# Renaming the semaphore hand-off method of the Vector-engine ordering helper `Chain` and its call sites in binning, node and expert routing stages

A Trainium2 kernel in raw Bass, reviewed for correctness before it was run.

## The reference

~~~python
import numpy as np
import jax
import jax.numpy as jnp
def _softmax(x, axis=-1):
    return jax.nn.softmax(x, axis=axis)
def _gelu(x):
    return jax.nn.gelu(x, approximate=True)
def _silu(x):
    return jax.nn.silu(x)
def _sigmoid(x):
    return jax.nn.sigmoid(x)
def _layernorm(x, axis=-1, eps=1e-05):
    m = jnp.mean(x, axis=axis, keepdims=True)
    v = jnp.var(x, axis=axis, keepdims=True)
    return (x - m) / jnp.sqrt(v + eps)
def _scatter_add(tgt, idx, src, axis=0):
    return tgt.at[idx].add(src)
def _segment_sum(src, seg, n):
    return jax.ops.segment_sum(src, seg, n)
kernel_name = 'mk_gps_d1_gnn_r8_4cd7d1'
def setup_inputs(seed: int=0):
    np.random.seed(seed)
    _w = jnp.asarray
    def _rec_inputs():
        import jax
        import jax.numpy as jnp
        _gk = jax.random.key(seed)
        x = -0.0002117 + 1 * jax.random.normal(jax.random.fold_in(_gk, 1), (6250, 256), jnp.float32)
        _s = jax.random.randint(jax.random.fold_in(_gk, 2), (100000,), 0, 6250, jnp.int32)
        _d = jax.random.randint(jax.random.fold_in(_gk, 3), (100000,), 0, 6250, jnp.int32)
        _loop = jnp.arange(6250, dtype=jnp.int32)
        src = jnp.concatenate([_s, _d, _loop])
        dst = jnp.concatenate([_d, _s, _loop])
        _o = jnp.argsort(dst, stable=True)
        src = src[_o]
        dst = dst[_o]
        return (x, src, dst)
    x, src, dst = _rec_inputs()
    def _L0_gnn_setup():
        import jax, jax.numpy as jnp
        import numpy as np
        N_NODES = 12500
        N_EDGES = 200000
        IN_FEATS = 256
        OUT_FEATS = 64
        NHEAD = 4
        ALPHA = 0.2
        key = jax.random.key(seed)
        k1, k2, k3, k4, k5, k6 = jax.random.split(key, 6)
        stdv_w = np.sqrt(6.0 / (IN_FEATS + OUT_FEATS * NHEAD))
        stdv_a = np.sqrt(6.0 / (NHEAD + OUT_FEATS))
        return {'x': jax.random.normal(k1, (N_NODES, IN_FEATS), dtype=jnp.float32), 'W': jax.random.uniform(k2, (IN_FEATS, OUT_FEATS * NHEAD), minval=-stdv_w, maxval=stdv_w, dtype=jnp.float32), 'a_l': jax.random.uniform(k3, (1, NHEAD, OUT_FEATS), minval=-stdv_a, maxval=stdv_a, dtype=jnp.float32), 'a_r': jax.random.uniform(k4, (1, NHEAD, OUT_FEATS), minval=-stdv_a, maxval=stdv_a, dtype=jnp.float32), 'row': jax.random.randint(k5, (N_EDGES,), 0, N_NODES, dtype=jnp.int32), 'col': jax.random.randint(k6, (N_EDGES,), 0, N_NODES, dtype=jnp.int32)}
    _L0_gnn_all = _L0_gnn_setup()
    _L0_gnn_in = {k: v for k, v in _L0_gnn_all.items() if k in ('W', 'a_l', 'a_r')}
    del _L0_gnn_all
    def _L0_mix_setup():
        import jax, jax.numpy as jnp
        import numpy as np
        DIM = 256
        HEADS = 4
        DIM_HEAD = 32
        NUM_MEM = 4
        HIDDEN = HEADS * DIM_HEAD
        SCALE = DIM_HEAD ** (-0.5)
        def rmsnorm(x, g):
            n = jnp.linalg.norm(x, axis=-1, keepdims=True)
            return x / jnp.maximum(n, 1e-12) * g * x.shape[-1] ** 0.5
        key = jax.random.key(seed)
        ks = jax.random.split(key, 8)
        B, N = (4, 2048)
        return {'x': jax.random.normal(ks[0], (B, N, DIM), jnp.float32), 't': jax.random.normal(ks[1], (B,), jnp.float32), 'w_qkv': jax.random.normal(ks[2], (DIM, 3 * HIDDEN), jnp.float32) * 0.02, 'mem_kv': jax.random.normal(ks[3], (2, HEADS, DIM_HEAD, NUM_MEM), jnp.float32), 'w_out': jax.random.normal(ks[4], (HIDDEN, DIM), jnp.float32) * 0.02, 'b_out': jnp.zeros((DIM,), jnp.float32), 'g_out': jnp.ones((DIM,), jnp.float32), 'g_pre': jnp.ones((DIM,), jnp.float32)}
    _L0_mix_all = _L0_mix_setup()
    _L0_mix_in = {k: v for k, v in _L0_mix_all.items() if k in ('t', 'w_qkv', 'mem_kv', 'w_out', 'b_out', 'g_out', 'g_pre')}
    del _L0_mix_all
    def _L0_ffn_setup():
        import jax, jax.numpy as jnp
        import numpy as np
        TOP_K = 2
        LN_EPS = 1e-05
        key = jax.random.key(seed)
        ks = jax.random.split(key, 8)
        B, S, D, E, H = (16, 1024, 256, 8, 1024)
        x = jax.random.normal(ks[0], (B, S, D), dtype=jnp.float32)
        Wr = jax.random.normal(ks[1], (D, E), dtype=jnp.float32) * 0.1
        br = jnp.zeros((E,), dtype=jnp.float32)
        ln_g = jnp.ones((E, D), dtype=jnp.float32)
        ln_b = jnp.zeros((E, D), dtype=jnp.float32)
        W1 = jax.random.normal(ks[2], (E, D, H), dtype=jnp.float32) * (1.0 / np.sqrt(D))
        b1 = jnp.zeros((E, H), dtype=jnp.float32)
        W2 = jax.random.normal(ks[3], (E, H, D), dtype=jnp.float32) * (1.0 / np.sqrt(H))
        b2 = jnp.zeros((E, D), dtype=jnp.float32)
        return {'x': x, 'Wr': Wr, 'br': br, 'ln_g': ln_g, 'ln_b': ln_b, 'W1': W1, 'b1': b1, 'W2': W2, 'b2': b2}
    _L0_ffn_all = _L0_ffn_setup()
    _L0_ffn_in = {k: v for k, v in _L0_ffn_all.items() if k in ('Wr', 'br', 'ln_g', 'ln_b', 'W1', 'b1', 'W2', 'b2')}
    del _L0_ffn_all
    return {'x': x, 'src': src, 'dst': dst, 'L0_gnn_W': _L0_gnn_in['W'], 'L0_gnn_a_l': _L0_gnn_in['a_l'], 'L0_gnn_a_r': _L0_gnn_in['a_r'], 'L0_mix_t': _L0_mix_in['t'], 'L0_mix_w_qkv': _L0_mix_in['w_qkv'], 'L0_mix_mem_kv': _L0_mix_in['mem_kv'], 'L0_mix_w_out': _L0_mix_in['w_out'], 'L0_mix_b_out': _L0_mix_in['b_out'], 'L0_mix_g_out': _L0_mix_in['g_out'], 'L0_mix_g_pre': _L0_mix_in['g_pre'], 'L0_ffn_Wr': _L0_ffn_in['Wr'], 'L0_ffn_br': _L0_ffn_in['br'], 'L0_ffn_ln_g': _L0_ffn_in['ln_g'], 'L0_ffn_ln_b': _L0_ffn_in['ln_b'], 'L0_ffn_W1': _L0_ffn_in['W1'], 'L0_ffn_b1': _L0_ffn_in['b1'], 'L0_ffn_W2': _L0_ffn_in['W2'], 'L0_ffn_b2': _L0_ffn_in['b2']}
def reference(x, src, dst, L0_gnn_W, L0_gnn_a_l, L0_gnn_a_r, L0_mix_t, L0_mix_w_qkv, L0_mix_mem_kv, L0_mix_w_out, L0_mix_b_out, L0_mix_g_out, L0_mix_g_pre, L0_ffn_Wr, L0_ffn_br, L0_ffn_ln_g, L0_ffn_ln_b, L0_ffn_W1, L0_ffn_b1, L0_ffn_W2, L0_ffn_b2):
    import jax
    import jax.numpy as jnp
    def _L0_gnn_ref(x, W, a_l, a_r, row, col):
        import jax, jax.numpy as jnp
        import numpy as np
        N_NODES = 12500
        N_EDGES = 200000
        IN_FEATS = 256
        OUT_FEATS = 64
        NHEAD = 4
        ALPHA = 0.2
        n = x.shape[0]
        h = (x @ W).reshape(n, NHEAD, OUT_FEATS)
        h = jnp.where(jnp.isnan(h), 0.0, h)
        h_l = (a_l * h).sum(-1)
        h_r = (a_r * h).sum(-1)
        e = h_l[row] + h_r[col]
        e = jnp.where(e > 0, e, ALPHA * e)
        m = jax.ops.segment_max(e, row, num_segments=n)
        m = jnp.where(jnp.isfinite(m), m, 0.0)
        ex = jnp.exp(e - m[row])
        denom = jax.ops.segment_sum(ex, row, num_segments=n)
        att = ex / (denom[row] + 1e-16)
        msg = att[:, :, None] * h[col]
        out = jax.ops.segment_sum(msg, row, num_segments=n)
        return out.reshape(n, NHEAD * OUT_FEATS)
    def _L0_mix_ref(x, t, w_qkv, mem_kv, w_out, b_out, g_out, g_pre):
        import jax, jax.numpy as jnp
        import numpy as np
        DIM = 256
        HEADS = 4
        DIM_HEAD = 32
        NUM_MEM = 4
        HIDDEN = HEADS * DIM_HEAD
        SCALE = DIM_HEAD ** (-0.5)
        def rmsnorm(x, g):
            n = jnp.linalg.norm(x, axis=-1, keepdims=True)
            return x / jnp.maximum(n, 1e-12) * g * x.shape[-1] ** 0.5
        b, n, c = x.shape
        xn = rmsnorm(x, g_pre)
        qkv = xn @ w_qkv
        q, k, v = jnp.split(qkv, 3, axis=-1)
        def to_heads(z):
            return z.reshape(b, n, HEADS, DIM_HEAD).transpose(0, 2, 3, 1)
        q, k, v = map(to_heads, (q, k, v))
        mk = jnp.broadcast_to(mem_kv[0], (b, HEADS, DIM_HEAD, NUM_MEM))
        mv = jnp.broadcast_to(mem_kv[1], (b, HEADS, DIM_HEAD, NUM_MEM))
        k = jnp.concatenate([mk, k], axis=-1)
        v = jnp.concatenate([mv, v], axis=-1)
        q = jax.nn.softmax(q, axis=-2) * SCALE
        k = jax.nn.softmax(k, axis=-1)
        context = jnp.einsum('bhdn,bhen->bhde', k, v)
        out = jnp.einsum('bhde,bhdn->bhen', context, q)
        out = out.transpose(0, 3, 1, 2).reshape(b, n, HIDDEN)
        out = rmsnorm(out @ w_out + b_out, g_out)
        return out + x
    def _L0_ffn_ref(x, Wr, br, ln_g, ln_b, W1, b1, W2, b2):
        import jax, jax.numpy as jnp
        import numpy as np
        TOP_K = 2
        LN_EPS = 1e-05
        B, S, D = x.shape
        N = B * S
        xt = x.reshape(N, D)
        logits = xt @ Wr + br
        probs = jax.nn.softmax(logits, axis=-1)
        top_p, top_idx = jax.lax.top_k(probs, TOP_K)
        weights = top_p / top_p.sum(axis=-1, keepdims=True)
        mu = xt.mean(axis=-1, keepdims=True)
        var = ((xt - mu) ** 2).mean(axis=-1, keepdims=True)
        xn = (xt - mu) * jax.lax.rsqrt(var + LN_EPS)
        xe = xn[None, :, :] * ln_g[:, None, :] + ln_b[:, None, :]
        h = jax.nn.gelu(jnp.einsum('end,edh->enh', xe, W1) + b1[:, None, :], approximate=False)
        y = jnp.einsum('enh,ehd->end', h, W2) + b2[:, None, :]
        y_tok = jnp.transpose(y, (1, 0, 2))
        sel = jnp.take_along_axis(y_tok, top_idx[:, :, None], axis=1)
        out = (weights[:, :, None] * sel).sum(axis=1)
        return out.reshape(B, S, D)
    xn = _layernorm(x, axis=-1)
    x = x + _L0_gnn_ref(xn, L0_gnn_W, L0_gnn_a_l, L0_gnn_a_r, src, dst) + _L0_mix_ref(xn[None], L0_mix_t, L0_mix_w_qkv, L0_mix_mem_kv, L0_mix_w_out, L0_mix_b_out, L0_mix_g_out, L0_mix_g_pre)[0]
    x = x + _L0_ffn_ref(_layernorm(x, axis=-1)[None], L0_ffn_Wr, L0_ffn_br, L0_ffn_ln_g, L0_ffn_ln_b, L0_ffn_W1, L0_ffn_b1, L0_ffn_W2, L0_ffn_b2)[0]
    return x
_drawn_inputs = setup_inputs
def setup_inputs(seed=0):
    import zlib
    import numpy as np
    out = dict(_drawn_inputs(seed))
    spreads = {'L0_mix_b_out': (0.0, 0.1),
     'L0_mix_g_out': (1.0, 0.2),
     'L0_mix_g_pre': (1.0, 0.6),
     'L0_ffn_br': (0.0, 0.1),
     'L0_ffn_ln_g': (1.0, 0.2),
     'L0_ffn_ln_b': (0.0, 0.347),
     'L0_ffn_b1': (0.0, 0.331),
     'L0_ffn_b2': (0.0, 0.1)}
    factors = {'L0_mix_w_qkv': 8.0, 'L0_mix_mem_kv': 8.0, 'L0_mix_w_out': 8.0}
    for name, (base, spread) in spreads.items():
        noise = np.random.default_rng([zlib.crc32(name.encode()), seed]).standard_normal(out[name].shape)
        drawn = base * np.exp(spread * noise) if base else spread * noise
        out[name] = jnp.asarray(drawn.astype(out[name].dtype))
    for name, factor in factors.items():
        out[name] = (out[name] * factor).astype(out[name].dtype)
    return out
~~~

## The kernel before

This version passed the check below.

Parts that the change does not touch are left out, as marked.

~~~python
import concourse.bass as bass
from concourse import mybir
from contextlib import ExitStack
FP32 = mybir.dt.float32
BF16 = mybir.dt.bfloat16
I32 = mybir.dt.int32
ALU = mybir.AluOpType
ACT = mybir.ActivationFunctionType
AX = mybir.AxisListType.X
class Chain:
    def __init__(self, engine, sem):
        self.engine, self.sem, self.base, self.k, self.closed = engine, sem, 0, 0, True
    def turn(self, i, per):
        if self.closed:
            self.start, self.closed = self.base, False
        self.at, self.k, self.per = i * per + self.start, 0, per
        return self
    def straight(self):
        self.start = self.at = self.base
        self.k, self.per, self.closed = 0, None, False
        return self
    def link(self, instruction):
        self.k += 1
        instruction.then_inc(self.sem, 1)
        self.engine.wait_ge(self.sem, self.at + self.k)
    def signal(self, instruction, sem, count):
        instruction.then_inc(sem, 1)
        self.engine.wait_ge(sem, count)
    def done(self, turns):
        assert self.per in (None, self.k), (self.k, self.per)
        self.base, self.closed = self.start + turns * self.k, True
def first_then_rest(engine, turns, body):
# ... lines 33 to 35 left out
def gps_layer_kernel(nc, x, src, dst, gnn_w, gnn_al, gnn_ar, mix_wqkv, mix_mem, mix_wout, mix_bout,
                     mix_gout, mix_gpre, wr, br, ln_g, ln_b, w1, b1, w2, b2, out):
    P = 128
    N, D = x.shape
    E = src.shape[0]
    NT = (N + P - 1) // P
    LAST = N - (NT - 1) * P
    HEADS, HD = gnn_al.shape[1], gnn_al.shape[2]
    HP = HD + 1
    KC = D // P
    EP = 125
    EC = E // EP
    assert EP * EC == E
    GT = 4
    G = GT * P
    UN = 4
    NG = (E + NT * (G - 1)) // G
    TURNS = (NG + UN - 1) // UN
    NG = TURNS * UN
    assert TURNS <= P
    NSLOT = NG * G
    COLBITS = 13
    assert NT * P <= 1 << COLBITS
    PADCOL = NT * P - 1
    PADREC = (P << COLBITS) + PADCOL
    TW = HEADS * HP + 6
    SK = 10
    STURNS = EC // SK
    assert SK * STURNS == EC
    MH, MD, MM = mix_mem.shape[1], mix_mem.shape[2], mix_mem.shape[3]
    HID = MH * MD
    QW = 3 * HID
    NE, FH = w1.shape[0], w1.shape[2]
    FC = FH // P
    FT = 4
    BIG = 1e30
    LN_EPS = 1e-5
    slots = nc.dram_tensor("slots", [NSLOT, 1], I32).ap()
    table = nc.dram_tensor("table", [NT * P, TW], FP32).ap()
    top = ExitStack()
    def sem(name):
        return top.enter_context(nc.semaphore(name))
    def sb(stack, name, shape, dt=FP32):
        return stack.enter_context(nc.sbuf_tensor(name, shape, dt))
    def pb(stack, name, shape, dt=FP32):
        return stack.enter_context(nc.psum_tensor(name, shape, dt))
    with top:
        X = sb(top, "X", [P, NT, D])
# ... lines 84 to 96 left out
def binning_and_nodes(nc, v):
    P, N, D, E, NT, LAST, HEADS, HD, HP, KC = (v[k] for k in ("P", "N", "D", "E", "NT", "LAST", "HEADS", "HD", "HP", "KC"))
    EP, EC, G, NG, NSLOT, COLBITS, PADREC, SK, STURNS, TW = (v[k] for k in ("EP", "EC", "G", "NG", "NSLOT", "COLBITS", "PADREC", "SK", "STURNS", "TW"))
    MH, MD, MM, HID, QW, BIG, LN_EPS = (v[k] for k in ("MH", "MD", "MM", "HID", "QW", "BIG", "LN_EPS"))
# ... lines 101 to 103 left out
    LG = G.bit_length() - 1
    PAIR = MM
    with ExitStack() as s:
# ... lines 107 to 130 left out
        with ExitStack() as s2:
# ... lines 132 to 152 left out
            def _(pool):
                pool.memset(padrec[:], PADREC).then_inc(sc, 1)
                pool.iota(iota_row[:], pattern=[[1, P]], base=0, channel_multiplier=0, allow_small_or_imprecise_dtypes=True).then_inc(sc, 1)
                pool.iota(iota_i[:], pattern=[[0, 1]], base=0, channel_multiplier=1).then_inc(sc, 1)
                pool.iota(giota[:], pattern=[[1, NG]], base=0, channel_multiplier=0, allow_small_or_imprecise_dtypes=True).then_inc(sc, 1)
                pool.memset(ones[:], 1.0).then_inc(sc, 1)
                pool.memset(zeros[:], 0.0).then_inc(sc, 1)
                pool.memset(X[:, NT - 1, :], 0.0).then_inc(sc, 1)
            @block.vector
            def _(dve):
# ... lines 163 to 183 left out
                c.done(NT)
                dve.nop().then_inc(sdv, 1)
                dve.wait_ge(spe, 1)
                c.straight()
                c.link(dve.tensor_scalar(groups_i[:], ps_total[:, 0:NT], float(G - 1), None, ALU.add))
                c.link(dve.tensor_single_scalar(groups_i[:], groups_i[:], LG, ALU.logical_shift_right))
                c.link(dve.tensor_copy(groups_f[:], groups_i[:]))
                c.link(dve.tensor_tensor_scan(start_row[:], groups_f[:], zeros[:], 0.0, ALU.add, ALU.add))
                c.link(dve.tensor_tensor(start_row[:], start_row[:], groups_f[:], ALU.subtract))
                c.link(dve.scalar_tensor_tensor(before[:], start_row[0:EP, :], float(G), ps_before[:, 0:NT], ALU.mult, ALU.add))
                c.link(dve.tensor_scalar(col_i[:], ps_col[0:NT, 0:1], float(G - 1), None, ALU.add))
                c.link(dve.tensor_single_scalar(col_i[:], col_i[:], LG, ALU.logical_shift_right))
                c.signal(dve.tensor_copy(col_f[:], col_i[:]), sdv, 2)
                dve.wait_ge(spe, 2)
                c.link(dve.tensor_copy(start_col[:], ps_col[0:NT, 1:2]))
                c.done(1)
                c.straight()
                c.signal(dve.tensor_scalar(reached[:], giota[:], start_col[:], None, ALU.is_ge), sdv, 3)
                c.done(1)
                with dve.Fori(0, NT) as b:
                    c.turn(b, 4)
                    c.link(dve.tensor_scalar(mask, bin_f, iota_row[0:EP, bass.ds(b, 1)], None, ALU.is_equal))
                    c.link(dve.tensor_tensor_scan(scan, mask, mask, before[:, bass.ds(b, 1)], ALU.add, ALU.max))
                    c.link(dve.tensor_tensor(part, scan, mask, ALU.mult))
                    c.link(dve.tensor_tensor(rank, rank, part, ALU.add))
# ... lines 209 to 215 left out
            def _(pe):
                pe.wait_ge(sdv, 1)
                pe.matmul(ps_before[:, 0:NT], tri[0:EP, 0:EP], counts[:], start=True, stop=True)
                pe.matmul(ps_total[:, 0:NT], ones[0:EP, :], counts[:], start=True, stop=True)
                pe.matmul(ps_col[0:NT, 0:1], counts[:], ones[0:EP, 0:1], start=True, stop=True).then_inc(spe, 1)
                pe.wait_ge(sdv, 2)
                pe.matmul(ps_col[0:NT, 1:2], tri[0:NT, 0:NT], col_f[:], start=True, stop=True).then_inc(spe, 1)
                pe.wait_ge(sdv, 3)
                pe.matmul(ps_block[0:1, 0:NG], ones[0:NT, 0:1], reached[:], start=True, stop=True).then_inc(spe, 1)
        nodes(nc, {**v, **locals()})
def nodes(nc, v):
    P, N, D, E, NT, LAST, HEADS, HD, HP, KC = (v[k] for k in ("P", "N", "D", "E", "NT", "LAST", "HEADS", "HD", "HP", "KC"))
    EP, EC, G, NG, NSLOT, COLBITS, PADREC, SK, STURNS, TW = (v[k] for k in ("EP", "EC", "G", "NG", "NSLOT", "COLBITS", "PADREC", "SK", "STURNS", "TW"))
    MH, MD, MM, HID, QW, BIG, LN_EPS = (v[k] for k in ("MH", "MD", "MM", "HID", "QW", "BIG", "LN_EPS"))
    X, ident, identb, iota_row, iota_i, iota_p, ones, hl, acc = (v[k] for k in ("X", "ident", "identb", "iota_row", "iota_i", "iota_p", "ones", "hl", "acc"))
    sem, sb, pb, slots, table, records, qkv = (v[k] for k in ("sem", "sb", "pb", "slots", "table", "records", "qkv"))
    GW = HEADS * HD
    with ExitStack() as s:
# ... lines 234 to 296 left out
        S = {n: sem(n) for n in names}
# ... lines 298 to 329 left out
        def _(act):
# ... lines 331 to 344 left out
            with nc.allow_non_contiguous_dma(reason="a column of scales"):
                act.dma_start(gpre, v["mix_gpre"].rearrange("(k p) -> p k", p=P)).then_inc(ld, 16)
            act.wait_ge(S["moments_done"], 1)
            act.activation(sig, rstd, ACT.Sqrt).then_inc(S["sigma_ready"], 1)
            act.activation(rms, var, ACT.Sqrt).then_inc(S["sigma_ready"], 1)
            def store_row(i, u):
                act.wait_ge(S[f"row_ready{u}"], i + 1)
                act.dma_start(table_rows[:, bass.ds(i * 2 + u, 1), :].rearrange("p a c -> p (a c)"),
                              row_tile[:, u, :, :].rearrange("p h c -> p (h c)")).then_inc(S[f"rows_stored{u}"], 16)
            def tile(i, u):
                t = i * 2 + u
# ... lines 356 to 368 left out
            def pair(i):
                tile(i, 0)
                tile(i, 1)
            act.wait_ge(S["normed"], 1)
            first_then_rest(act, NT // 2, pair)
            tile(NT // 2, 0)
            store_row(NT // 2, 0)
            act.wait_ge(S["q_shifted"], 1)
            act.activation(qkv[:, :, 0:HID], qkv[:, :, 0:HID], ACT.Exp).then_inc(S["q_exp"], 1)
            act.wait_ge(S["k_shifted"], 1)
            act.activation(mem_e, mem_k, ACT.Exp, bias=kmax[:, 1:2]).then_inc(S["mem_ready"], 1)
            def ktile_exp(i, u):
                t = i * 2 + u
                if not isinstance(i, int) or i > 0:
                    act.wait_ge(S["k_used"], t - 1)
                act.activation(ktile[:, u, :], qkv[:, bass.ds(t, 1), HID:2 * HID].rearrange("p a c -> p (a c)"), ACT.Exp).then_inc(S["k_exp"], 1)
            def kpair(i):
                ktile_exp(i, 0)
# ... lines 387 to 389 left out
            def mix_tile(i, u):
# ... lines 391 to 396 left out
                act.activation(junk, ps_g[u][:, 0:D], ACT.Square, accum_out=n2[:, bass.ds(t, 1)]).then_inc(S["act_chain"], 1)
                act.activation(qkv[:, bass.ds(t, 1), HID:HID + D].rearrange("p a c -> p (a c)"), ps_g[u][:, 0:D], ACT.Copy).then_inc(S["mix_kept"], 1)
                act.wait_ge(S["act_chain"], t + 1)
            def mix_pair(i):
# ... lines 401 to 405 left out
            act.activation(n2, n2, ACT.Sqrt).then_inc(S["mix_sigma"], 1)
            act.wait_ge(S["split_ready"], 1)
            with nc.allow_non_contiguous_dma(reason="24 bytes of each row"):
                act.dma_start(table[:, HEADS * HP:TW].rearrange("(t p) c -> p t c", p=P),
# ... lines 410 to 414 left out
        def _(dve):
# ... lines 416 to 420 left out
            c.straight()
            c.link(dve.tensor_tensor(mean, stats[:, :, 1], stats[:, :, 4], ALU.add))
            c.link(dve.tensor_tensor(var, stats[:, :, 1], stats[:, :, 4], ALU.subtract))
            c.link(dve.tensor_tensor(rms, stats[:, :, 2], stats[:, :, 5], ALU.add))
            c.link(dve.tensor_scalar(mean, mean, 0.5, None, ALU.mult))
            c.link(dve.scalar_tensor_tensor(var, var, 0.25, var, ALU.mult, ALU.mult))
            c.link(dve.scalar_tensor_tensor(var, rms, 1.0 / D, var, ALU.mult, ALU.add))
            c.signal(dve.tensor_scalar(rstd, var, LN_EPS, None, ALU.add), S["moments_done"], 1)
            dve.wait_ge(S["sigma_ready"], 2)
            c.link(dve.reciprocal(rstd, sig))
            c.done(1)
            c.straight()
            c.link(dve.tensor_tensor(rms, rms, rstd, ALU.mult))
            c.link(dve.tensor_scalar(rms, rms, float(D) ** 0.5, 1e-12, ALU.mult, ALU.max))
            c.link(dve.reciprocal(rms, rms))
            c.link(dve.tensor_scalar(rms, rms, float(D) ** 0.5, None, ALU.mult))
# ... lines 437 to 442 left out
            for h in range(MH):
                ins = dve.tensor_scalar(blockm[:, h * MD:(h + 1) * MD], p5.to_broadcast([P, MD]), float(h), MD ** -0.5, ALU.is_equal, ALU.mult)
            c.link(ins)
            c.link(dve.tensor_scalar(padneg, iota_p[:], float(LAST), -BIG, ALU.is_ge, ALU.mult))
            c.done(1)
            def tile(i, u):
                t = i * 2 + u
                later = not isinstance(i, int) or i > 0
                tt = bass.ds(t, 1)
                c.turn(t, 6)
                if later:
                    dve.wait_ge(S["transposed"], t - 1)
                c.signal(dve.tensor_scalar(xn[:, u, :], X[:, tt, :].rearrange("p a c -> p (a c)"), mean[:, tt], rstd[:, tt], ALU.subtract, ALU.mult), S["normed"], t + 1)
                c.link(dve.tensor_tensor(X[:, tt, :].rearrange("p a c -> p (a c)"), X[:, tt, :].rearrange("p a c -> p (a c)"), xn[:, u, :], ALU.add))
                if later:
                    dve.wait_ge(S[f"rows_stored{u}"], 16 * i)
                c.link(dve.memset(row_tile[:, u, :, 0:HD], 0.0))
                dve.wait_ge(S["h_copied"], t + 1)
                c.link(dve.tensor_tensor(nanmask, h_raw[:, u, :], ps_g[u][:, 0:GW], ALU.is_equal))
                dve.sem_inc(S["mask_made"], 1)
                c.signal(dve.copy_predicated(row_tile[:, u, :, 0:HD], nanmask.bitcast(I32).rearrange("p (h c) -> p h c", h=HEADS),
                                           ps_g[u][:, 0:GW].rearrange("p (h c) -> p h c", h=HEADS)), S["heads_kept"], t + 1)
                for n in range(2):
                    ins = dve.tensor_tensor(prod[:, n * GW:(n + 1) * GW].rearrange("p (h c) -> p h c", h=HEADS), row_tile[:, u, :, 0:HD],
                                            a_both[:, n * GW:(n + 1) * GW].rearrange("p (h c) -> p h c", h=HEADS), ALU.mult)
                    c.link(ins)
                dve.tensor_reduce(hl[:, tt, :].rearrange("p a h -> p (a h)"), prod[:, GW:2 * GW].rearrange("p (h c) -> p h c", h=HEADS), AX, ALU.add)
                c.link(dve.tensor_reduce(hr[:, bass.ds(t * HEADS, HEADS)], prod[:, 0:GW].rearrange("p (h c) -> p h c", h=HEADS), AX, ALU.add))
                c.signal(dve.tensor_scalar(row_tile[:, u, :, HD], hr[:, bass.ds(t * HEADS, HEADS)], 1.0, None, ALU.mult), S[f"row_ready{u}"], i + 1)
            def pair(i):
                tile(i, 0)
                tile(i, 1)
            first_then_rest(dve, NT // 2, pair)
            tile(NT // 2, 0)
            c.done(NT)
            dve.wait_ge(S["qkv_kept"], NT)
            c.straight()
            q = qkv[:, :, 0:HID].rearrange("p t (h d) -> p t h d", h=MH)
            def per_head(a):
                return a.rearrange("p (t h) -> p t h", h=MH).unsqueeze(3).broadcast_to([P, NT, MH, MD])
            c.link(dve.tensor_reduce(qstat.rearrange("p (t h) -> p t h", h=MH), q, AX, ALU.max))
            c.signal(dve.tensor_tensor(q, q, per_head(qstat), ALU.subtract), S["q_shifted"], 1)
            k_all = qkv[:, :, HID:2 * HID]
            c.link(dve.tensor_scalar(k_all[:, NT - 1, :], k_all[:, NT - 1, :], padneg, None, ALU.add))
            c.signal(dve.tensor_reduce(kcol, k_all.rearrange("p t c -> p c t"), AX, ALU.max), S["k_column"], 1)
            dve.wait_ge(S["k_column_t"], 1)
            c.link(dve.tensor_reduce(kmax[:, 0:1], ps_m[:, 0:P], AX, ALU.max))
            c.link(dve.tensor_reduce(kmax[:, 1:2], mem_k, AX, ALU.max))
            c.link(dve.tensor_tensor(kmax[:, 0:1], kmax[:, 0:1], kmax[:, 1:2], ALU.max))
            c.link(dve.tensor_scalar(kmax[:, 1:2], kmax[:, 0:1], -1.0, None, ALU.mult))
            c.signal(dve.tensor_scalar(kdiag, ident[:], kmax[:, 0:1], None, ALU.mult), S["k_diag"], 1)
            dve.wait_ge(S["k_row"], 1)
            c.link(dve.tensor_copy(krow, ps_m[:, P:2 * P]))
            c.signal(dve.tensor_tensor(k_all, k_all, krow.unsqueeze(1).broadcast_to([P, NT, HID]), ALU.subtract), S["k_shifted"], 1)
            dve.wait_ge(S["q_exp"], 1)
            c.link(dve.tensor_reduce(qsum.rearrange("p (t h) -> p t h", h=MH), q, AX, ALU.add))
            c.link(dve.reciprocal(qsum, qsum))
            dve.wait_ge(S["mem_t"], 1)
            dve.memset(memvt[:, HID:HID + 1], 1.0)
            dve.tensor_copy(memkt[0:MM, :], ps_m[0:MM, 256:256 + HID])
            c.signal(dve.tensor_copy(memvt[0:MM, 0:HID], ps_m[0:MM, 384:384 + HID]), S["mem_t_kept"], 1)
            parts = split.rearrange("p (t c) -> p t c", t=NT).bitcast(BF16)
            hr3 = hr.rearrange("p (t h) -> p t h", h=HEADS)
            res3 = res.rearrange("p (t h) -> p t h", h=HEADS)
            c.link(dve.tensor_copy(parts[:, :, 0:4], hr3))
            c.link(dve.tensor_tensor(res3, hr3, parts[:, :, 0:4], ALU.subtract))
            c.link(dve.tensor_copy(parts[:, :, 4:8], res3))
            c.link(dve.tensor_tensor(res3, res3, parts[:, :, 4:8], ALU.subtract))
            c.signal(dve.tensor_copy(parts[:, :, 8:12], res3), S["split_ready"], 1)
            dve.wait_ge(S["context"], 1)
            c.link(dve.reciprocal(ctx_r, ps_c[:, HID:HID + 1]))
            c.signal(dve.scalar_tensor_tensor(ctx_n, ps_c[:, 0:HID], ctx_r, blockm, ALU.mult, ALU.mult), S["context_n"], 1)
            c.done(1)
            c.straight()
            dve.wait_ge(S["context_t"], 1)
            c.signal(dve.tensor_copy(ctx_t, ps_m[:, 0:P]), S["context_t_kept"], 1)
            dve.wait_ge(S["wc_done"], 1)
            c.signal(dve.tensor_copy(wc, ps_m[:, 0:D]), S["wc_kept"], 1)
            def q_tile(i, u):
                t = i * 2 + u
                if not isinstance(i, int) or i > 0:
                    dve.wait_ge(S["q_t"], t - 1)
                sums = qsum[:, bass.ds(t * MH, MH)].unsqueeze(2).broadcast_to([P, MH, MD])
                dve.tensor_tensor(qs[:, u, :].rearrange("p (h d) -> p h d", h=MH),
                                  qkv[:, bass.ds(t, 1), 0:HID].rearrange("p a (h d) -> p (a h) d", h=MH), sums, ALU.mult).then_inc(S["q_scaled"], 1)
            def q_pair(i):
                q_tile(i, 0)
# ... lines 530 to 532 left out
            dve.wait_ge(S["mix_sigma"], 1)
            c.link(dve.tensor_scalar(n2, n2, 1e-12, None, ALU.max))
            c.link(dve.reciprocal(n2, n2))
            c.done(1)
            with dve.Fori(0, NT) as t:
                c.turn(t, 2)
                y = qkv[:, bass.ds(t, 1), HID:HID + D].rearrange("p a c -> p (a c)")
                xt = X[:, bass.ds(t, 1), :].rearrange("p a c -> p (a c)")
                c.link(dve.scalar_tensor_tensor(y, y, n2[:, bass.ds(t, 1)], gout, ALU.mult, ALU.mult))
# ... lines 542 to 544 left out
        def _(pe):
            def transposes(t, u):
                pe.wait_ge(S["normed"], t + 1)
                for k in range(KC):
                    ins = pe.transpose(ps_t[u][:, k, :], xn[:, u, k * P:(k + 1) * P], ident[:])
# ... lines 550 to 568 left out
            tile(NT // 2, 0)
            pe.wait_ge(S["k_column"], 1)
            pe.transpose(ps_m[:, 0:P], kcol, ident[:]).then_inc(S["k_column_t"], 1)
            pe.wait_ge(S["k_diag"], 1)
            pe.matmul(ps_m[:, P:2 * P], ones[:], kdiag, start=True, stop=True).then_inc(S["k_row"], 1)
            pe.wait_ge(S["mem_ready"], 1)
            pe.transpose(ps_m[0:MM, 256:256 + P], mem_e, ident[:])
            pe.transpose(ps_m[0:MM, 384:384 + P], mem_v, ident[:]).then_inc(S["mem_t"], 1)
            pe.wait_ge(S["mem_t_kept"], 1)
            pe.matmul(ps_c[:, 0:HID + 1], memkt[0:MM, :], memvt[0:MM, :], start=True, stop=False)
            def context(i, u):
# ... lines 580 to 588 left out
            pe.nop().then_inc(S["context"], 1)
            pe.wait_ge(S["context_n"], 1)
            pe.transpose(ps_m[:, 0:P], ctx_n, ident[:]).then_inc(S["context_t"], 1)
            pe.wait_ge(S["context_t_kept"], 1)
            pe.matmul(ps_m[:, 0:D], ctx_t, wout, start=True, stop=True).then_inc(S["wc_done"], 1)
            pe.wait_ge(S["wc_kept"], 1)
            def mix_tile(i, u):
                t = i * 2 + u
# ... lines 597 to 599 left out
                pe.wait_ge(S["q_scaled"], t + 1)
                pe.transpose(ps_t[u][:, 0, :], qs[:, u, :], ident[:]).then_inc(S["q_t"], 1)
                pe.wait_ge(S["q_t_kept"], t + 1)
                pe.matmul(ps_g[u][:, 0:D], qt[:, u, :], wc, start=True, stop=False)
# ... lines 604 to 609 left out
def attention(nc, v):
    P, N, D, NT, HEADS, HD, HP, G, GT, NG, UN, TURNS, COLBITS, TW, BIG = (v[k] for k in (
# ... lines 612 to 615 left out
    TILES = UN * GT
    MAIN = TURNS // 16 * 16
    with ExitStack() as s:
# ... lines 619 to 672 left out
        with ExitStack() as s2:
# ... lines 674 to 694 left out
            S = {n: sem(n) for n in names}
# ... lines 696 to 726 left out
            def _(act):
# ... lines 728 to 738 left out
                def step(i, u):
# ... lines 740 to 746 left out
                    heads = rows[:, u, :, 0:HEADS * HP].rearrange("p k (h c) -> p k h c", h=HEADS)
                    act.activation(heads[:, :, :, HD], logit[:], ACT.Exp).then_inc(S["exp_made"], 1)
                    if exists(g + 2):
                        turn_logits(g + 2, u)
                turns(act, step)
            @block.vector
            def _(dve):
# ... lines 754 to 759 left out
                def edge_mask(i, u):
                    g = i * UN + u
                    wait(dve, "summed", g - 1)
                    rank = rank_e[:, bass.ds(i, 1), u * GT:(u + 1) * GT].rearrange("p a k -> p (a k)").unsqueeze(2).broadcast_to([P, GT, P])
                    dve.tensor_tensor(in_row[:, u % 2, :, :], iota_row[:].unsqueeze(1).broadcast_to([P, GT, P]), rank, ALU.is_equal).then_inc(S["in_row_made"], 1)
                def accumulate(g, u, b):
                    a = acc[:, bass.ds(b, 1), :].rearrange("p a c -> p (a c)")
                    a4 = acc[:, bass.ds(b, 1), :].rearrange("p a (h c) -> p (a h) c", h=HEADS)
                    wait(dve, "scale_made", g + 1)
                    wait(dve, "acc_added", g)
                    dve.tensor_tensor(a4, a4, scale[:, u % 2, :].unsqueeze(2).broadcast_to([P, HEADS, HP]), ALU.mult).then_inc(S["acc_scaled"], 1)
                    wait(dve, "acc_scaled", g + 1)
                    wait(dve, "summed", g + 1)
# ... lines 773 to 777 left out
                def step(i, u):
# ... lines 779 to 789 left out
                    wait(dve, "masked", g + 1)
                    dve.tensor_reduce(largest[:], ps_max[:], AX, ALU.max).then_inc(S["largest_found"], 1)
                    dve.tensor_scalar(row_side[:, u % 2, 0:HEADS], left, 1.0, None, ALU.mult)
                    wait(dve, "largest_found", g + 1)
                    c.link(dve.tensor_tensor(bound[:], largest[:], left, ALU.add))
                    c.link(dve.scalar_tensor_tensor(bound[:], bound[:], 0.2, bound[:], ALU.mult, ALU.max))
                    dve.tensor_tensor(new, bound[:], so_far, ALU.max).then_inc(S["row_side_made"], 1)
                    wait(dve, "row_side_made", g + 1)
                    wait(dve, "scale_made", g - 1)
                    dve.tensor_tensor(delta[:, u % 2, :], so_far, new, ALU.subtract).then_inc(S["delta_made"], 1)
                    wait(dve, "delta_made", g + 1)
                    c.link(dve.tensor_scalar(so_far, new, 1.0, None, ALU.mult))
# ... lines 802 to 809 left out
                    c.link(dve.scalar_tensor_tensor(logit[:], logit[:], 0.2, logit[:], ALU.mult, ALU.max))
                    dve.tensor_tensor(logit[:], logit[:], edge[:, :, HEADS:2 * HEADS], ALU.subtract).then_inc(S["logit_made"], 1)
                    if exists(g + 1):
                        edge_mask(i + (u + 1) // UN, (u + 1) % UN)
                    wait(dve, "exp_made", g + 1)
                    dve.tensor_tensor(heads[:, :, :, 0:HD], heads[:, :, :, 0:HD],
                                      heads[:, :, :, HD:HP].broadcast_to([P, GT, HEADS, HD]), ALU.mult).then_inc(S["messages_made"], 1)
                    if u == UN - 1:
                        blocks[-1] = b
# ... lines 819 to 876 left out
def experts(nc, v):
    P, N, D, NT, LAST, KC, NE, FH, FC, LN_EPS = (v[k] for k in ("P", "N", "D", "NT", "LAST", "KC", "NE", "FH", "FC", "LN_EPS"))
# ... lines 879 to 881 left out
    SG = 256
    ST = SG // P
    EG = (2 * NT * P + NE * (SG - 1)) // SG
    EG += EG % 2
    in_slots = nc.dram_tensor("in_slots", [EG * SG, D], FP32).ap()
    out_slots = nc.dram_tensor("out_slots", [EG * SG, D], FP32).ap()
    with ExitStack() as s:
# ... lines 889 to 895 left out
        with ExitStack() as s2:
# ... lines 897 to 921 left out
            S = {n: sem(n) for n in names}
            block = s2.enter_context(nc.Block())
            FILL = 14 * P
# ... lines 925 to 949 left out
            def _(act):
                def sigma(n):
                    act.wait_ge(S["f_moments"], n)
                    act.activation(sig[:], tmp[:], ACT.Sqrt).then_inc(S["f_sigma"], 1)
                sigma(1)
                def tile(i, u):
# ... lines 956 to 965 left out
                sigma(2)
                act.wait_ge(S["logits_shifted"], 1)
                act.activation(prob[:], prob[:], ACT.Exp).then_inc(S["prob_made"], 1)
            @block.vector
            def _(dve):
                c = Chain(dve, S["f_chain"])
                def moments(mean, rstd, n):
                    c.link(dve.tensor_tensor(mean, stats[:, :, 1], stats[:, :, 4], ALU.add))
                    c.link(dve.tensor_tensor(rstd, stats[:, :, 1], stats[:, :, 4], ALU.subtract))
                    c.link(dve.tensor_tensor(tmp[:], stats[:, :, 2], stats[:, :, 5], ALU.add))
                    c.link(dve.tensor_scalar(mean, mean, 0.5, None, ALU.mult))
                    c.link(dve.scalar_tensor_tensor(rstd, rstd, 0.25, rstd, ALU.mult, ALU.mult))
                    c.link(dve.scalar_tensor_tensor(tmp[:], tmp[:], 1.0 / D, rstd, ALU.mult, ALU.add))
                    c.signal(dve.tensor_scalar(tmp[:], tmp[:], LN_EPS, None, ALU.add), S["f_moments"], n)
                    dve.wait_ge(S["f_sigma"], n)
                    c.link(dve.reciprocal(rstd, sig[:]))
                with dve.Fori(0, NT) as t:
                    c.turn(t, 1)
                    c.link(dve.bn_stats(stats[:, bass.ds(t, 1), :].rearrange("p a c -> p (a c)"), X[:, bass.ds(t, 1), :].rearrange("p a c -> p (a c)")))
                c.done(NT)
                c.straight()
                moments(mean1[:], rstd1[:], 1)
                c.link(dve.tensor_scalar(tri[:], iota_row[:], iota_p[:], None, ALU.is_gt))
                c.done(1)
                def tile(i, u):
                    t = i * 2 + u
                    later = not isinstance(i, int) or i > 0
                    tt = bass.ds(t, 1)
                    if later:
                        dve.wait_ge(S["u_turned"], t - 1)
                    c.turn(t, 1)
                    c.signal(dve.tensor_scalar(u_tile[:, u, :], X[:, tt, :].rearrange("p a c -> p (a c)"), mean1[:, tt], rstd1[:, tt],
                                               ALU.subtract, ALU.mult), S["u_made"], t + 1)
                    c.link(dve.bn_stats(stats[:, tt, :].rearrange("p a c -> p (a c)"), u_tile[:, u, :]))
                    dve.wait_ge(S["logits_done"], t + 1)
                    dve.tensor_scalar(prob[:, tt, :].rearrange("p a c -> p (a c)"), ps_l[u][:, 0:NE], 1.0, None, ALU.mult).then_inc(S["logits_kept"], 1)
                def pair(i):
                    tile(i, 0)
# ... lines 1004 to 1008 left out
                c.straight()
                moments(mean2[:], rstd2[:], 2)
                def each(a):
                    return a.unsqueeze(2).broadcast_to([P, NT, NE])
                orders = order[:].unsqueeze(1).broadcast_to([P, NT, NE])
                c.link(dve.tensor_reduce(red[:], prob[:], AX, ALU.max))
                c.signal(dve.tensor_tensor(prob[:], prob[:], each(red[:]), ALU.subtract), S["logits_shifted"], 1)
                dve.wait_ge(S["prob_made"], 1)
                dve.wait_ge(S["zeroed"], 4)
                def choose(values, chosen, top):
                    c.link(dve.tensor_reduce(top, values, AX, ALU.max))
                    c.link(dve.tensor_tensor(chosen, values, each(top), ALU.is_equal))
                    c.link(dve.tensor_tensor(chosen, chosen, orders, ALU.mult))
                    c.link(dve.tensor_reduce(red[:], chosen, AX, ALU.max))
                    c.link(dve.tensor_tensor(chosen, each(red[:]), orders, ALU.is_equal))
                choose(prob[:], sel[:], weight[:, :, 0])
                c.link(dve.scalar_tensor_tensor(rest[:], sel[:], -2.0, prob[:], ALU.mult, ALU.add))
                choose(rest[:], sel2[:], weight[:, :, 1])
                c.link(dve.tensor_tensor(red[:], weight[:, :, 0], weight[:, :, 1], ALU.add))
                c.link(dve.reciprocal(red[:], red[:]))
                c.link(dve.tensor_tensor(weight[:], weight[:], red[:].unsqueeze(2).broadcast_to([P, NT, 2]), ALU.mult))
                c.link(dve.tensor_tensor(rest[:], sel[:], sel2[:], ALU.add))
                c.signal(dve.tensor_reduce(count[:], rest[:].rearrange("p t e -> p e t"), AX, ALU.add), S["counted"], 1)
                dve.wait_ge(S["count_summed"], 1)
                c.link(dve.tensor_scalar(groups_i[:], ps_s[:, 16:16 + NE], float(SG - 1), None, ALU.add))
                c.link(dve.tensor_single_scalar(groups_i[:], groups_i[:], SG.bit_length() - 1, ALU.logical_shift_right))
                c.link(dve.tensor_copy(groups_f[:], groups_i[:]))
                c.link(dve.tensor_tensor_scan(start[:], groups_f[:], zero8[:], 0.0, ALU.add, ALU.add))
                c.link(dve.tensor_tensor(start[:], start[:], groups_f[:], ALU.subtract))
                c.link(dve.scalar_tensor_tensor(before[:], start[:], float(SG), ps_s[:, 0:NE], ALU.mult, ALU.add))
                for e in range(NE):
                    ins = dve.tensor_tensor_scan(pos[:, :, e], rest[:, :, e], rest[:, :, e], before[:, e:e + 1], ALU.add, ALU.max)
                c.link(ins)
                for n, chosen in enumerate((sel, sel2)):
                    c.link(dve.tensor_tensor(chosen[:], chosen[:], pos[:], ALU.mult))
                    c.link(dve.tensor_reduce(slot_of[:, :, n], chosen[:], AX, ALU.add))
                c.link(dve.tensor_scalar(slot_of[:], slot_of[:], -1.0, None, ALU.add))
                c.link(dve.tensor_tensor(reached[:], gno[:], start[0:1, :].unsqueeze(1).broadcast_to([1, EG, NE]), ALU.is_ge))
                c.link(dve.tensor_reduce(expert_f[:], reached[:], AX, ALU.add))
                c.link(dve.tensor_scalar(expert_of[:], expert_f[:], -1.0, None, ALU.add))
                dve.wait_ge(S["weights_turned"], 1)
# ... lines 1050 to 1053 left out
            def _(pe):
                pe.wait_ge(S["f_loaded"], 96)
                for n in range(2):
                    pe.transpose(ps_w[:, n * NE * KC:(n + 1) * NE * KC], gb_rows[:, n, :], ident[0:NE * KC, 0:NE * KC])
                pe.transpose(ps_w[:, 128:128 + NE * FC], b1_rows[:], ident[0:NE * FC, 0:NE * FC]).then_inc(S["weights_turned"], 1)
                def tile(i, u):
                    t = i * 2 + u
# ... lines 1061 to 1074 left out
                tile(NT // 2, 0)
                pe.wait_ge(S["counted"], 1)
                pe.matmul(ps_s[:, 0:NE], tri[:], count[:], start=True, stop=True)
                pe.matmul(ps_s[:, 16:16 + NE], ones[:], count[:], start=True, stop=True).then_inc(S["count_summed"], 1)
        with ExitStack() as s2:
            u_tile = sb(s2, "d_u", [P, 2, D])
            v_tile = sb(s2, "d_v", [P, 2, D])
            slot_tile = sb(s2, "d_slot", [P, 2, 2], I32)
            S = {n: sem(n) for n in ("d_normed", "d_ready", "d_taken", "dispatched0", "dispatched1")}
            block = s2.enter_context(nc.Block())
            @block.vector
            def _(dve):
                def tile(i, u):
# ... lines 1088 to 1091 left out
                    dve.tensor_scalar(u_tile[:, u, :], X[:, tt, :].rearrange("p a c -> p (a c)"), mean1[:, tt], rstd1[:, tt],
                                      ALU.subtract, ALU.mult).then_inc(S["d_normed"], 1)
                    if not isinstance(i, int) or i > 0:
                        dve.wait_ge(S[f"dispatched{u}"], i * 32)
                    dve.tensor_scalar(slot_tile[:, u, :], slot_of[:, tt, :].rearrange("p a c -> p (a c)"), 1.0, None, ALU.mult)
                    dve.wait_ge(S["d_normed"], t + 1)
                    dve.tensor_scalar(v_tile[:, u, :], u_tile[:, u, :], mean2[:, tt], rstd2[:, tt], ALU.subtract, ALU.mult).then_inc(S["d_ready"], 1)
                def pair(i):
                    tile(i, 0)
# ... lines 1101 to 1117 left out
        with ExitStack() as s2:
# ... lines 1119 to 1127 left out
            S = {n: sem(n) for n in ("w1_in0", "w1_in1", "w2_in0", "w2_in1", "slots_in0", "slots_in1", "sp_passed", "x_turned", "xt_made", "hidden_done",
# ... lines 1129 to 1224 left out
        with ExitStack() as s2:
            CB = 4
# ... lines 1227 to 1229 left out
            S = {n: sem(n) for n in ["c_chain", "c_taken", "combined", "c_ready", "stored"] + [f"c_staged{u}" for u in range(CB)] + [f"c_in{u}" for u in range(CB)]}
            block = s2.enter_context(nc.Block())
            TURNS = NT // CB
# ... lines 1233 to 1278 left out
_INS = ["x", "src", "dst", "L0_gnn_W", "L0_gnn_a_l", "L0_gnn_a_r", "L0_mix_w_qkv", "L0_mix_mem_kv", "L0_mix_w_out", "L0_mix_b_out",
        "L0_mix_g_out", "L0_mix_g_pre", "L0_ffn_Wr", "L0_ffn_br", "L0_ffn_ln_g", "L0_ffn_ln_b", "L0_ffn_W1", "L0_ffn_b1", "L0_ffn_W2",
        "L0_ffn_b2"]
_OUTS = [((6250, 256), "float32")]
def kernel(**inputs):
# ... lines 1284 to 1289 left out
    for name in _INS:
        a = _np.ascontiguousarray(inputs[name])
        arrays[f"in_{name}_dram"] = a
        args.append(nc.dram_tensor(f"in_{name}_dram", a.shape, _mybir.dt.from_np(a.dtype), kind="ExternalInput").ap())
    for i, (shape, dtype) in enumerate(_OUTS):
        dt = _mybir.dt.from_np(_np.dtype(dtype))
        args.append(nc.dram_tensor(f"out_{i}_dram", shape, dt, kind="ExternalOutput").ap())
# ... lines 1297 to 1300 left out
~~~

## The change

The helper `Chain` orders consecutive Vector-engine instructions through one private semaphore with `link`. A second method marks an instruction whose result another engine consumes: it increments a named semaphore and makes the Vector engine wait on it too. The change calls that method `publish` instead of `signal`, so that its name says the result is made visible outside the chain. The emitted instructions are meant to stay the same.

~~~diff
--- before.py
+++ after.py
@@ -22,9 +22,9 @@
     def link(self, instruction):
         self.k += 1
         instruction.then_inc(self.sem, 1)
         self.engine.wait_ge(self.sem, self.at + self.k)
-    def signal(self, instruction, sem, count):
+    def publish(self, instruction, sem, count):
         instruction.then_inc(sem, 1)
         self.engine.wait_ge(sem, count)
     def done(self, turns):
         assert self.per in (None, self.k), (self.k, self.per)
@@ -192,14 +192,14 @@
                 c.link(dve.tensor_tensor(start_row[:], start_row[:], groups_f[:], ALU.subtract))
                 c.link(dve.scalar_tensor_tensor(before[:], start_row[0:EP, :], float(G), ps_before[:, 0:NT], ALU.mult, ALU.add))
                 c.link(dve.tensor_scalar(col_i[:], ps_col[0:NT, 0:1], float(G - 1), None, ALU.add))
                 c.link(dve.tensor_single_scalar(col_i[:], col_i[:], LG, ALU.logical_shift_right))
-                c.signal(dve.tensor_copy(col_f[:], col_i[:]), sdv, 2)
+                c.publish(dve.tensor_copy(col_f[:], col_i[:]), sdv, 2)
                 dve.wait_ge(spe, 2)
                 c.link(dve.tensor_copy(start_col[:], ps_col[0:NT, 1:2]))
                 c.done(1)
                 c.straight()
-                c.signal(dve.tensor_scalar(reached[:], giota[:], start_col[:], None, ALU.is_ge), sdv, 3)
+                c.publish(dve.tensor_scalar(reached[:], giota[:], start_col[:], None, ALU.is_ge), sdv, 3)
                 c.done(1)
                 with dve.Fori(0, NT) as b:
                     c.turn(b, 4)
                     c.link(dve.tensor_scalar(mask, bin_f, iota_row[0:EP, bass.ds(b, 1)], None, ALU.is_equal))
@@ -424,9 +424,9 @@
             c.link(dve.tensor_tensor(rms, stats[:, :, 2], stats[:, :, 5], ALU.add))
             c.link(dve.tensor_scalar(mean, mean, 0.5, None, ALU.mult))
             c.link(dve.scalar_tensor_tensor(var, var, 0.25, var, ALU.mult, ALU.mult))
             c.link(dve.scalar_tensor_tensor(var, rms, 1.0 / D, var, ALU.mult, ALU.add))
-            c.signal(dve.tensor_scalar(rstd, var, LN_EPS, None, ALU.add), S["moments_done"], 1)
+            c.publish(dve.tensor_scalar(rstd, var, LN_EPS, None, ALU.add), S["moments_done"], 1)
             dve.wait_ge(S["sigma_ready"], 2)
             c.link(dve.reciprocal(rstd, sig))
             c.done(1)
             c.straight()
@@ -451,25 +451,25 @@
                 tt = bass.ds(t, 1)
                 c.turn(t, 6)
                 if later:
                     dve.wait_ge(S["transposed"], t - 1)
-                c.signal(dve.tensor_scalar(xn[:, u, :], X[:, tt, :].rearrange("p a c -> p (a c)"), mean[:, tt], rstd[:, tt], ALU.subtract, ALU.mult), S["normed"], t + 1)
+                c.publish(dve.tensor_scalar(xn[:, u, :], X[:, tt, :].rearrange("p a c -> p (a c)"), mean[:, tt], rstd[:, tt], ALU.subtract, ALU.mult), S["normed"], t + 1)
                 c.link(dve.tensor_tensor(X[:, tt, :].rearrange("p a c -> p (a c)"), X[:, tt, :].rearrange("p a c -> p (a c)"), xn[:, u, :], ALU.add))
                 if later:
                     dve.wait_ge(S[f"rows_stored{u}"], 16 * i)
                 c.link(dve.memset(row_tile[:, u, :, 0:HD], 0.0))
                 dve.wait_ge(S["h_copied"], t + 1)
                 c.link(dve.tensor_tensor(nanmask, h_raw[:, u, :], ps_g[u][:, 0:GW], ALU.is_equal))
                 dve.sem_inc(S["mask_made"], 1)
-                c.signal(dve.copy_predicated(row_tile[:, u, :, 0:HD], nanmask.bitcast(I32).rearrange("p (h c) -> p h c", h=HEADS),
+                c.publish(dve.copy_predicated(row_tile[:, u, :, 0:HD], nanmask.bitcast(I32).rearrange("p (h c) -> p h c", h=HEADS),
                                            ps_g[u][:, 0:GW].rearrange("p (h c) -> p h c", h=HEADS)), S["heads_kept"], t + 1)
                 for n in range(2):
                     ins = dve.tensor_tensor(prod[:, n * GW:(n + 1) * GW].rearrange("p (h c) -> p h c", h=HEADS), row_tile[:, u, :, 0:HD],
                                             a_both[:, n * GW:(n + 1) * GW].rearrange("p (h c) -> p h c", h=HEADS), ALU.mult)
                     c.link(ins)
                 dve.tensor_reduce(hl[:, tt, :].rearrange("p a h -> p (a h)"), prod[:, GW:2 * GW].rearrange("p (h c) -> p h c", h=HEADS), AX, ALU.add)
                 c.link(dve.tensor_reduce(hr[:, bass.ds(t * HEADS, HEADS)], prod[:, 0:GW].rearrange("p (h c) -> p h c", h=HEADS), AX, ALU.add))
-                c.signal(dve.tensor_scalar(row_tile[:, u, :, HD], hr[:, bass.ds(t * HEADS, HEADS)], 1.0, None, ALU.mult), S[f"row_ready{u}"], i + 1)
+                c.publish(dve.tensor_scalar(row_tile[:, u, :, HD], hr[:, bass.ds(t * HEADS, HEADS)], 1.0, None, ALU.mult), S[f"row_ready{u}"], i + 1)
             def pair(i):
                 tile(i, 0)
                 tile(i, 1)
             first_then_rest(dve, NT // 2, pair)
@@ -480,45 +480,45 @@
             q = qkv[:, :, 0:HID].rearrange("p t (h d) -> p t h d", h=MH)
             def per_head(a):
                 return a.rearrange("p (t h) -> p t h", h=MH).unsqueeze(3).broadcast_to([P, NT, MH, MD])
             c.link(dve.tensor_reduce(qstat.rearrange("p (t h) -> p t h", h=MH), q, AX, ALU.max))
-            c.signal(dve.tensor_tensor(q, q, per_head(qstat), ALU.subtract), S["q_shifted"], 1)
+            c.publish(dve.tensor_tensor(q, q, per_head(qstat), ALU.subtract), S["q_shifted"], 1)
             k_all = qkv[:, :, HID:2 * HID]
             c.link(dve.tensor_scalar(k_all[:, NT - 1, :], k_all[:, NT - 1, :], padneg, None, ALU.add))
-            c.signal(dve.tensor_reduce(kcol, k_all.rearrange("p t c -> p c t"), AX, ALU.max), S["k_column"], 1)
+            c.publish(dve.tensor_reduce(kcol, k_all.rearrange("p t c -> p c t"), AX, ALU.max), S["k_column"], 1)
             dve.wait_ge(S["k_column_t"], 1)
             c.link(dve.tensor_reduce(kmax[:, 0:1], ps_m[:, 0:P], AX, ALU.max))
             c.link(dve.tensor_reduce(kmax[:, 1:2], mem_k, AX, ALU.max))
             c.link(dve.tensor_tensor(kmax[:, 0:1], kmax[:, 0:1], kmax[:, 1:2], ALU.max))
             c.link(dve.tensor_scalar(kmax[:, 1:2], kmax[:, 0:1], -1.0, None, ALU.mult))
-            c.signal(dve.tensor_scalar(kdiag, ident[:], kmax[:, 0:1], None, ALU.mult), S["k_diag"], 1)
+            c.publish(dve.tensor_scalar(kdiag, ident[:], kmax[:, 0:1], None, ALU.mult), S["k_diag"], 1)
             dve.wait_ge(S["k_row"], 1)
             c.link(dve.tensor_copy(krow, ps_m[:, P:2 * P]))
-            c.signal(dve.tensor_tensor(k_all, k_all, krow.unsqueeze(1).broadcast_to([P, NT, HID]), ALU.subtract), S["k_shifted"], 1)
+            c.publish(dve.tensor_tensor(k_all, k_all, krow.unsqueeze(1).broadcast_to([P, NT, HID]), ALU.subtract), S["k_shifted"], 1)
             dve.wait_ge(S["q_exp"], 1)
             c.link(dve.tensor_reduce(qsum.rearrange("p (t h) -> p t h", h=MH), q, AX, ALU.add))
             c.link(dve.reciprocal(qsum, qsum))
             dve.wait_ge(S["mem_t"], 1)
             dve.memset(memvt[:, HID:HID + 1], 1.0)
             dve.tensor_copy(memkt[0:MM, :], ps_m[0:MM, 256:256 + HID])
-            c.signal(dve.tensor_copy(memvt[0:MM, 0:HID], ps_m[0:MM, 384:384 + HID]), S["mem_t_kept"], 1)
+            c.publish(dve.tensor_copy(memvt[0:MM, 0:HID], ps_m[0:MM, 384:384 + HID]), S["mem_t_kept"], 1)
             parts = split.rearrange("p (t c) -> p t c", t=NT).bitcast(BF16)
             hr3 = hr.rearrange("p (t h) -> p t h", h=HEADS)
             res3 = res.rearrange("p (t h) -> p t h", h=HEADS)
             c.link(dve.tensor_copy(parts[:, :, 0:4], hr3))
             c.link(dve.tensor_tensor(res3, hr3, parts[:, :, 0:4], ALU.subtract))
             c.link(dve.tensor_copy(parts[:, :, 4:8], res3))
             c.link(dve.tensor_tensor(res3, res3, parts[:, :, 4:8], ALU.subtract))
-            c.signal(dve.tensor_copy(parts[:, :, 8:12], res3), S["split_ready"], 1)
+            c.publish(dve.tensor_copy(parts[:, :, 8:12], res3), S["split_ready"], 1)
             dve.wait_ge(S["context"], 1)
             c.link(dve.reciprocal(ctx_r, ps_c[:, HID:HID + 1]))
-            c.signal(dve.scalar_tensor_tensor(ctx_n, ps_c[:, 0:HID], ctx_r, blockm, ALU.mult, ALU.mult), S["context_n"], 1)
+            c.publish(dve.scalar_tensor_tensor(ctx_n, ps_c[:, 0:HID], ctx_r, blockm, ALU.mult, ALU.mult), S["context_n"], 1)
             c.done(1)
             c.straight()
             dve.wait_ge(S["context_t"], 1)
-            c.signal(dve.tensor_copy(ctx_t, ps_m[:, 0:P]), S["context_t_kept"], 1)
+            c.publish(dve.tensor_copy(ctx_t, ps_m[:, 0:P]), S["context_t_kept"], 1)
             dve.wait_ge(S["wc_done"], 1)
-            c.signal(dve.tensor_copy(wc, ps_m[:, 0:D]), S["wc_kept"], 1)
+            c.publish(dve.tensor_copy(wc, ps_m[:, 0:D]), S["wc_kept"], 1)
             def q_tile(i, u):
                 t = i * 2 + u
                 if not isinstance(i, int) or i > 0:
                     dve.wait_ge(S["q_t"], t - 1)
@@ -975,9 +975,9 @@
                     c.link(dve.tensor_tensor(tmp[:], stats[:, :, 2], stats[:, :, 5], ALU.add))
                     c.link(dve.tensor_scalar(mean, mean, 0.5, None, ALU.mult))
                     c.link(dve.scalar_tensor_tensor(rstd, rstd, 0.25, rstd, ALU.mult, ALU.mult))
                     c.link(dve.scalar_tensor_tensor(tmp[:], tmp[:], 1.0 / D, rstd, ALU.mult, ALU.add))
-                    c.signal(dve.tensor_scalar(tmp[:], tmp[:], LN_EPS, None, ALU.add), S["f_moments"], n)
+                    c.publish(dve.tensor_scalar(tmp[:], tmp[:], LN_EPS, None, ALU.add), S["f_moments"], n)
                     dve.wait_ge(S["f_sigma"], n)
                     c.link(dve.reciprocal(rstd, sig[:]))
                 with dve.Fori(0, NT) as t:
                     c.turn(t, 1)
@@ -993,9 +993,9 @@
                     tt = bass.ds(t, 1)
                     if later:
                         dve.wait_ge(S["u_turned"], t - 1)
                     c.turn(t, 1)
-                    c.signal(dve.tensor_scalar(u_tile[:, u, :], X[:, tt, :].rearrange("p a c -> p (a c)"), mean1[:, tt], rstd1[:, tt],
+                    c.publish(dve.tensor_scalar(u_tile[:, u, :], X[:, tt, :].rearrange("p a c -> p (a c)"), mean1[:, tt], rstd1[:, tt],
                                                ALU.subtract, ALU.mult), S["u_made"], t + 1)
                     c.link(dve.bn_stats(stats[:, tt, :].rearrange("p a c -> p (a c)"), u_tile[:, u, :]))
                     dve.wait_ge(S["logits_done"], t + 1)
                     dve.tensor_scalar(prob[:, tt, :].rearrange("p a c -> p (a c)"), ps_l[u][:, 0:NE], 1.0, None, ALU.mult).then_inc(S["logits_kept"], 1)
@@ -1011,9 +1011,9 @@
                 def each(a):
                     return a.unsqueeze(2).broadcast_to([P, NT, NE])
                 orders = order[:].unsqueeze(1).broadcast_to([P, NT, NE])
                 c.link(dve.tensor_reduce(red[:], prob[:], AX, ALU.max))
-                c.signal(dve.tensor_tensor(prob[:], prob[:], each(red[:]), ALU.subtract), S["logits_shifted"], 1)
+                c.publish(dve.tensor_tensor(prob[:], prob[:], each(red[:]), ALU.subtract), S["logits_shifted"], 1)
                 dve.wait_ge(S["prob_made"], 1)
                 dve.wait_ge(S["zeroed"], 4)
                 def choose(values, chosen, top):
                     c.link(dve.tensor_reduce(top, values, AX, ALU.max))
@@ -1027,9 +1027,9 @@
                 c.link(dve.tensor_tensor(red[:], weight[:, :, 0], weight[:, :, 1], ALU.add))
                 c.link(dve.reciprocal(red[:], red[:]))
                 c.link(dve.tensor_tensor(weight[:], weight[:], red[:].unsqueeze(2).broadcast_to([P, NT, 2]), ALU.mult))
                 c.link(dve.tensor_tensor(rest[:], sel[:], sel2[:], ALU.add))
-                c.signal(dve.tensor_reduce(count[:], rest[:].rearrange("p t e -> p e t"), AX, ALU.add), S["counted"], 1)
+                c.publish(dve.tensor_reduce(count[:], rest[:].rearrange("p t e -> p e t"), AX, ALU.add), S["counted"], 1)
                 dve.wait_ge(S["count_summed"], 1)
                 c.link(dve.tensor_scalar(groups_i[:], ps_s[:, 16:16 + NE], float(SG - 1), None, ALU.add))
                 c.link(dve.tensor_single_scalar(groups_i[:], groups_i[:], SG.bit_length() - 1, ALU.logical_shift_right))
                 c.link(dve.tensor_copy(groups_f[:], groups_i[:]))
~~~

## The check

The check is the build for the chip, then a run in the instruction-level simulator with its race detector on. The run must end, and the outputs must be finite and agree with the reference within bounds. The ways it can end:

A. it passes
B. a data race: two accesses to the same memory (SBUF, PSUM or DRAM) that nothing orders, a PSUM bank conflict among them
C. a semaphore race: a wait that different increments can meet, or an increment or clear that is not ordered with a wait and can change what the wait sees
D. deadlock or hang: instructions wait on each other for ever, whether the build finds the cycle, the simulator stops, or the run times out
E. NaN or inf turns up in an output or on the way
F. wrong values: finite, but they differ from the reference by more than the check allows
G. a read of memory that was never written or still holds another tile's data, or an access out of bounds
H. the build refuses the kernel: no space, an operand or instruction that the hardware rules do not allow, or a check of the builder such as low-precision accumulation
I. the chip stops the program with an error

## The review, before the run

**What the change can affect.** Only a Python method name differs. The body is still `instruction.then_inc(sem, 1)` followed by `self.engine.wait_ge(sem, count)`. The risks are a call site that keeps the old name, a name collision, or an argument altered during the rename.

**Call sites.** The diff converts 19 calls.
- Binning has two: `col_f` and `reached`, on `sdv` counts 2 and 3.
- The nodes stage has thirteen: `moments_done`, `normed`, `heads_kept`, `row_ready`, `q_shifted`, `k_column`, `k_diag`, `k_shifted`, `mem_t_kept`, `split_ready`, `context_n`, `context_t_kept`, `wc_kept`.
- The experts stage has four: `f_moments`, `u_made`, `logits_shifted`, `counted`.

No `c.signal(` remains in the visible text after the edit. Attention and dispatch hand over with direct `.then_inc(...)` in the lines shown.

**Name collision.** `Chain` instances set `engine`, `sem`, `base`, `k`, `closed`, `start`, `at` and `per`. None is called `publish`, so the method is not shadowed. No subclass of `Chain` is visible.

**Arguments.** Comparing removed with added lines, each instruction, operand, semaphore and count is the same. The two multi-line calls, `copy_predicated` and the `u_tile` normalisation, keep their continuation lines inside the same parentheses.

**Chain counts.** `publish` does not raise `self.k`, as `signal` did not, so the assertion in `done` sees the same numbers.
- `c.turn(t, 6)` in the node tile: the X addition, the `memset`, `nanmask`, two `prod` multiplies and the `hr` reduction make six links. The three `publish` calls add none.
- `c.turn(t, 1)` in the expert tile: only the second `bn_stats` links. `u_made` is separate.
- `c.turn(b, 4)` in binning: mask, scan, part and rank make four.

**Semaphore values.**
- N = 6250 gives NT = 49. The node tiles run as 24 pairs and a tail, so `normed` and `heads_kept` reach 49 through waits of `t + 1`.
- `row_ready0` gets 25 increments and `row_ready1` gets 24, matched by `i + 1` on each side.
- `sdv` starts with `dve.nop().then_inc(sdv, 1)`, then reaches 2 and 3, which PE awaits in order.
- `f_moments` is raised in two calls with n = 1 and 2, and ScalarE awaits them with `sigma(1)` and `sigma(2)`.

**Same-engine ordering.** VectorE does not by itself make a result visible to its next instruction, as the Trainium skill says (VectorE: DVE Perf Modes). The wait inside the method supplies this. For example, the `xn` write is waited on before the addition into `X` reads it. That wait is kept.

**Buffers in flight.** `xn` reuse is still guarded by `transposed` at `t - 1`, and `row_tile` by `rows_stored{u}` at `16 * i`. `ps_m` is rewritten only after `context_t_kept` and `wc_kept`. Instructions, waits, PSUM banks, allocations and DMA shapes are untouched, so no new collision, uninitialised read or space problem can arise.

**Numerics.** No instruction, dtype or constant changes. The version before passed, and the emitted program should match it.

**Least trusted place.** It is the omitted text, chiefly the combine stage with `c_chain` and `c_ready`, the expert matmul stage, and the lines just after the `weights_turned` wait. A leftover `c.signal` there would raise an `AttributeError` while the kernel is being built, before any simulation. The diff reaches every visible use in three functions, and its hunks keep equal line numbers on both sides. That fits a whole-file substitution, so this residual risk is small.

A 96%, B 0.5%, C 0.5%, D 0.5%, E 0.2%, F 0.5%, G 0.2%, H 1.4%, I 0.2%

Forecast: A.

## The result

The version passed the check.

## Why

The edit changes a Python method name. The body is the same on both sides: `instruction.then_inc(sem, 1)`, then `self.engine.wait_ge(sem, count)`. Each removed line agrees with its added line in instruction, operands, semaphore and count. The version before passed the same check, so the argument needs only that the calls still resolve and emit what they did.

**A call left on the old name.** The diff converts 19 calls: two in binning, thirteen in nodes, four in experts. A leftover `c.signal(...)` on any executed path would raise `AttributeError` while the kernel is being built. The pass rules this out for every line that the build executes, the omitted ones included.

**A name that shadows the method.** `Chain` sets `engine`, `sem`, `base`, `k`, `closed`, `start`, `at` and `per` on itself. None of them is `publish`. An attribute of that name would have hidden the method on the instance.

**The private chain count.** `publish` leaves `self.k` alone, as `signal` did. `done` asserts `self.per in (None, self.k)`. In the node tile `c.turn(t, 6)` meets six links: the addition into `X`, the `memset`, `nanmask`, two `prod` multiplies and the `hr` reduction. Had the new method also raised `self.k`, the three published instructions would have made nine and the assertion would have stopped the build.

**The self-wait.** After the `xn` write the next instruction adds `xn` into `X`. What orders them is `wait_ge(S["normed"], t + 1)` inside `publish`. The Trainium skill (VectorE: DVE Perf Modes) reports that consecutive Vector instructions without a semaphore can read stale data. Reducing `publish` to the increment alone would have left this pair, and the `copy_predicated` write of `row_tile` with the `prod` multiply that reads it next, with no wait between them.

**Shared `ps_m`.** VectorE reads `ps_m[:, P:2 * P]` into `krow` before PE writes columns from 256 on. The path is the linked `krow` copy, then `k_shifted`, then the ScalarE `mem_e` activation, then `pe.wait_ge(S["mem_ready"], 1)`. One of these steps, `k_shifted`, is a renamed call, and its semaphore and count did not move. Publishing on another semaphore would have left ScalarE waiting on `k_shifted`, which no other line shown raises.

**Counts.** N = 6250 gives NT = 49, so 24 pairs and a tail. `normed` reaches 49; `row_ready0` reaches 25 and `row_ready1` reaches 24, each waited for as `i + 1`. `sdv` reaches 3, with PE waiting for 1, 2 and 3.

The evidence does not settle whether the two emitted programs are identical byte for byte, since no comparison of them is shown. A `signal` call in a branch that the build never enters would also go unseen. The slips named above are not run.

## On a chip

The rename adds no chip-specific risk, because by the code it leaves every instruction, semaphore and count as it was. The pass says nothing of hardware behaviour that the simulator does not model, and no chip run of either version is shown.

## The review in hindsight

The forecast was right. The deciding step was to compare the method body and each call's arguments, then to note that `publish` leaves `self.k` alone, so the assertion in `done` sees the old numbers. It also named the one real exposure, a leftover `c.signal` in omitted text, with its symptom at build time.

One sentence is inaccurate: "`ps_m` is rewritten only after `context_t_kept` and `wc_kept`". PE rewrites columns 0 to P of `ps_m` after `pe.wait_ge(S["context_n"], 1)`, and writes columns from 256 on after `mem_ready`. In the lines shown, the one write to `ps_m` that follows `context_t_kept` is the matmul into `ps_m[:, 0:D]`, and no write to `ps_m` follows `wc_kept`. For the columns from 256 on the ordering holds by the longer path through `k_shifted` and `mem_ready`, and for columns 0 to `P` by `context_n`; the review traced neither. The forecast did not depend on it, since the edit leaves those waits alone.

## What to carry to other kernels

For a rename in a helper that emits synchronisation, compare the body and every call's semaphore and count, then look for leftover uses and for an instance attribute of the new name. Check as well that the helper's own bookkeeping, here `self.k` against the assertion in `done`, is touched as before. Where nothing else orders a Vector instruction and the next one that reads its result, the engine's wait on its own increment is not decoration: the Trainium skill (VectorE: DVE Perf Modes) reports stale reads between consecutive Vector instructions without one, so a tidy-up must keep it or put an explicit drain in its place.
